# A change to a kernel

A Trainium2 kernel in raw Bass. Each change is traced through the code before it is run; then its result is given, and at the end why.

## The kernel

This version passes the check below. Parts that the changes do not touch are left out, as marked.

~~~python
from contextlib import ExitStack
import concourse.bass as bass
from concourse import mybir
f32 = mybir.dt.float32
i32 = mybir.dt.int32
ALU = mybir.AluOpType
ACT = mybir.ActivationFunctionType
AX = mybir.AxisListType
P = 128
BIG = 1e30
LN_EPS = 1e-5
BN_EPS = 1e-5
# ... lines 13 to 15 left out
GT = 4
RING = 4
CB = 4
class Chain:
    def __init__(self, eng, sem):
        self.eng, self.sem, self.base, self.n = eng, sem, 0, 0
# ... lines 22 to 30 left out
    def one(self, ins):
        self.base += 1
        self.n = self.base
        ins.then_inc(self.sem, 1)
        self.eng.wait_ge(self.sem, self.n)
def build(nc, x, src, dst, edge_attr, g0_w1, g0_b1, g0_w2, g0_b2, g0_eps, g1_w1, g1_b1, g1_w2, g1_b2,
          g1_gamma, g1_beta, g2_wl, g2_wr, g2_att, g2_bias, g3_w, g3_b, g3_wln, out):
    N = x.shape[0]
    E = src.shape[0]
    ITERS = -(-E // (P * GT * RING))
    GROUPS = ITERS * RING
    T = GROUPS * GT
    NB = -(-N // P)
    CHUNKS = -(-(NB + 1) // CB)
    NBP = CHUNKS * CB
    NW = NBP * P
    CHAINS = 32
# ... lines 48 to 54 left out
    with ctx:
        def sb(name, shape, dt=f32):
            return ctx.enter_context(nc.sbuf_tensor(name, shape, dt))
        def sem(name):
            return ctx.enter_context(nc.semaphore(name))
# ... lines 60 to 66 left out
        sorted_x = dram("sorted_x", [NW, P])
        dst_line = dram("dst_line", [T * P + 2], i32)
        X = sb("X", [P, NBP, P])
        H = sb("H", [P, NBP, P])
        HT = sb("HT", [P, NW + 4])
        AD = sb("AD", [P, 2, NW + 4])
        ACC, DEG = AD[:, 0, :], AD[:, 1, :]
        SRC = sb("SRC", [P, T])
        LD = sb("LD", [P, T])
        WIN = sb("WIN", [1, T], i32)
        GWIN = sb("GWIN", [1, GROUPS], i32)
        spread = sb("spread", [1, GROUPS])
        away = sb("away", [1, T])
        EA = sb("EA", [P, RING * GT, P])
        G = sb("G", [P, RING * GT, P])
        MSG = sb("MSG", [P, 2 * GT, P])
        OH = sb("OH", [P, RING * GT, P])
        OHT = OH[:, 2 * GT:4 * GT, :]
        EL = sb("EL", [P, T, HEADS])
        IDX = sb("IDX", [P, RING * GT], i32)
        ident = sb("ident", [P, P])
        iota_row = sb("iota_row", [P, P])
        ones = sb("ones", [P, P])
        W = {n: sb("w_" + n, [P, P]) for n in ("g0_1", "g0_2", "g1_1", "g1_2", "g3", "ln_raw", "ln")}
# ... lines 91 to 97 stand in the diff
        SD, RS, NM = (sb(n, [P, NBP]) for n in ("SD", "RS", "NM"))
        consts = sb("consts", [P, 2])
        small = sb("small", [P, 8])
        carry_rows = sb("carry_rows", [1, 2 * P])
        carry = sb("carry", [1, HEADS, CHAINS + 1])
        ends = sb("ends", [1, 2], i32)
        flag = sb("flag", [1, 2], i32)
        LABEL = sb("LABEL", [P, NBP], i32)
        PS = ctx.enter_context(nc.psum_tensor("PS", [P, 8, GT * P], f32))
        S, F = HT[:, 0:SL], HT[:, SL:2 * SL]
        NEW = ACC[:, 0:SL + 1]
        KEEP = ACC[:, SL + 1:2 * SL + 2]
        assert 2 * SL + 2 <= NW + 4
        raw = G[:].bitcast(i32)
        assert TG * 2 <= RING * GT
        dst_raw, src_raw = raw[:, 0:TG, :], raw[:, TG:2 * TG, :]
        dst_f, src_f = EA[:, 0:TG, :], EA[:, TG:2 * TG, :]
        loc_f = MSG[:, 0:TG, :]
        next_raw, badly = H[:, 0:TG, :].bitcast(i32), H[:, TG:2 * TG, :]
        flat = lambda buf: buf[:].rearrange("p b f -> p (b f)")
        HITS, PROD = flat(X), flat(H)
        PLACE, NEWID, NODE = ACC[:, 0:NW], HT[:, 0:NW], DEG[:, 0:NW]
        lower = OH[:, 0, :]
        x_stage, pair, ea_stage = OH[:, 1, :], small[:, 0:2], EA[:, RING * GT - 1, :]
        sorted_in = flat(H)[:, 0:TG * P * 2].rearrange("p (g f two) -> p g f two", f=P, two=2)
        assert E % P > 1 and 2 * TG < RING * GT and 2 * TG <= NBP
        B01, B02, B11, B3, GAM, BET, E1, ATT = range(8)
        s_pre = sem("constants_ready")
        s_w = sem("weights_loaded")
# ... lines 127 to 130 left out
        s_ix = sem("edge_tables_ready")
        s_line = sem("dst_line_written")
        s_chain = sem("vector_step_done")
        s_achain = sem("scalar_step_done")
# ... lines 135 to 140 stand in the diff
        s_bva = sem("batch_variance_ready")
        s_dsd = sem("degree_roots_ready")
        s_ln = sem("norm_scales_ready")
        s_h = sem("h_ready")
        s_tab = sem("table_written")
        s_tp = sem("h_transposed")
        s_acc0 = sem("accumulator_started")
        s_ht = sem("ht_ready")
# ... lines 149 to 158 left out
        s_add = sem("tile_added")
# ... lines 160 to 191 left out
        s_out = sem("output_written")
# ... lines 193 to 232 left out
        def chunks(eng, body):
            with eng.Fori(0, CHUNKS // 2) as j:
                body(2 * j, 0)
                body(2 * j + 1, 1)
            body(CHUNKS - 1, 0)
# ... lines 238 to 240 left out
        def nodes(buf, c):
            return buf[:, bass.ds(c * CB, CB), :]
        def wide(buf, c):
            return buf[:, bass.ds(c * (CB * P), CB * P)]
# ... lines 245 to 251 left out
        tail_slot = FULL - (ITERS - 1) * RING * GT
        def ea_before(q):
            return 16 * ITERS + (16 if q == tail_slot // GT else 0)
# ... lines 255 to 258 left out
        def _(sp):
            def edges(view, ap, n):
# ... lines 261 to 264 left out
                sp.dma_start(view[last:last + 1, full, 0:n - FULL * P], ap[FULL * P:n].unsqueeze(0)).then_inc(s_raw, 16)
            sp.wait_ge(s_pre, 1)
# ... lines 267 to 269 left out
            sp.dma_start(X[:, 0:NB - 1, :], x[0:(NB - 1) * P, :].rearrange("(b p) f -> p b f", p=P)).then_inc(s_x, 16)
            sp.dma_start(X[0:REST, NB - 1, :], x[(NB - 1) * P:N, :]).then_inc(s_x, 16)
            for name, ap in (("g0_1", g0_w1), ("g0_2", g0_w2), ("g1_1", g1_w1), ("g1_2", g1_w2), ("g3", g3_w), ("ln_raw", g3_wln)):
                sp.dma_start(W[name][:], ap).then_inc(s_w, 16)
            sp.dma_start(WLR[:, 0:P], g2_wl).then_inc(s_w, 16)
            sp.dma_start(WLR[:, P:2 * P], g2_wr).then_inc(s_w, 16)
            for c, ap in ((B01, g0_b1), (B02, g1_b2), (B11, g1_b1), (B3, g3_b), (GAM, g1_gamma), (BET, g1_beta)):
                sp.dma_start(cols[:, c:c + 1], ap.unsqueeze(1)).then_inc(s_w, 16)
# ... lines 278 to 284 stand in the diff
                        (view[0:T - whole * P, whole], ap[whole * P * P:T * P].rearrange("(p f) -> p f", f=P)))
            sp.wait_ge(s_flag, 1)
            with sp.If(disordered(sp) != 0):
                sp.wait_ge(s_sxs, 1)
                with sp.Fori(0, FULL) as t:
                    sp.wait_ge(s_sew, t * 16)
                    sp.dma_start(ea_stage, edge_attr[bass.ds(t * P, P), :]).then_inc(s_sea, 16)
# ... lines 292 to 296 left out
                sp.wait_ge(s_sxw, NBP * 16)
                sp.dma_start(X[:], sorted_x.rearrange("(b p) f -> p b f", p=P)).then_inc(s_sld, 16)
                whole = T // P
                sp.dma_start(sorted_in[:, 0:whole].rearrange("p g f two -> p g (f two)"),
                             sorted_pairs[0:whole * P * P, :].rearrange("(g p f) two -> p g (f two)", p=P, f=P)).then_inc(s_sld, 16)
                sp.dma_start(sorted_in[0:T - whole * P, whole].rearrange("p f two -> p (f two)"),
                             sorted_pairs[whole * P * P:T * P, :].rearrange("(p f) two -> p (f two)", f=P)).then_inc(s_sld, 16)
# ... lines 304 to 306 left out
            sp.dma_start(dst_line[0:1].unsqueeze(0), ends[:, 0:1]).then_inc(s_line, 16)
            sp.dma_start(dst_line[T * P + 1:T * P + 2].unsqueeze(0), ends[:, 1:2]).then_inc(s_line, 16)
            def store_table(n, count):
                view = table[n].rearrange("(b p) f -> p b f", p=P)
                def one(c, _):
                    sp.wait_ge(s_h, c + (CHUNKS * count + 1))
                    sp.dma_start(view[:, bass.ds(c * CB, CB), :], nodes(H, c)).then_inc(s_tab, 16)
                chunks(sp, one)
            store_table(0, 0)
            def load_layer0(rows_of_edges):
                ea_view = rows_of_edges[0:FULL * P, :].rearrange("(t p) f -> p t f", p=P)
                def load_ea(i, q, tiles=GT):
                    sp.wait_ge(s_msg, i * RING + (q + 1))
                    sp.dma_start(EA[:, q * GT:q * GT + tiles, :], ea_view[:, bass.ds(i * (RING * GT) + q * GT, tiles), :]).then_inc(s_ea[q], 16)
# ... lines 321 to 341 left out
            def store_lr(c, par):
                sp.wait_ge(s_lrc, c + 1)
                sp.dma_start(hl_view[:, bass.ds(c * CB, CB), :], EA[:, par * CB:(par + 1) * CB, :]).then_inc(s_lrt[par], 16)
                sp.dma_start(hr_view[:, bass.ds(c * CB, CB), :], G[:, par * CB:(par + 1) * CB, :]).then_inc(s_lrt[par], 16)
# ... lines 346 to 348 left out
            def load_windows(starts, q, grouped):
                for k in range(1 if grouped else GT):
                    sp.dma_start(EA[:, q * GT + k, :], hl_table[bass.ds(starts[q if grouped else q * GT + k], P), :]).then_inc(s_win[q], 16)
            def keep_xj(i, q):
                sp.wait_ge(s_gath[q], i * (16 * GT) + 16 * GT * (GA * ITERS + 1))
                sp.dma_start(xj_store[bass.ds(i * RING + q, 1), :, :].rearrange("a p f -> p (a f)"),
                             G[:, q * GT:(q + 1) * GT, :].rearrange("p k f -> p (k f)")).then_inc(s_xj[q], 16)
            def attention_loads(grouped):
# ... lines 357 to 359 left out
                with sp.Fori(0, ITERS - 1) as i:
# ... lines 361 to 365 left out
                for q in range(RING):
                    keep_xj(ITERS - 1, q)
            either(sp, attention_loads)
            sp.wait_ge(s_zz, GROUPS)
            def load_xj(i, q):
                sp.wait_ge(s_msg, i * RING + (GROUPS + q + 1))
                sp.dma_start(EA[:, q * GT:(q + 1) * GT, :].rearrange("p k f -> p (k f)"),
                             xj_store[bass.ds(i * RING + q, 1), :, :].rearrange("a p f -> p (a f)")).then_inc(s_ea[q], 16)
            for q in range(RING):
                sp.wait_ge(s_xj[q], 16 * ITERS)
            with sp.Fori(0, ITERS) as i:
                for q in range(RING):
                    load_xj(i, q)
            g3_view = table[3].rearrange("(b p) f -> p b f", p=P)
            def store_g3(c, par):
# ... lines 381 to 388 stand in the diff
                    sp.dma_start(out[bass.ds(b * P, n), :], G[0:n, 0, :]).then_inc(s_out, 16)
                with sp.Fori(0, NB - 1) as b:
                    put_back(b, P)
# ... lines 392 to 400 stand in the diff
            nc.gpsimd.memset(src_raw, 0)
# ... lines 402 to 419 stand in the diff
                nc.gpsimd.affine_select(out=lower, in_=ones[:], compare_op=ALU.is_gt, fill=0.0, base=0,
                                        pattern=[[1, P]], channel_multiplier=-1).then_inc(s_scon, 1)
                with pool.Fori(0, NBP) as b:
                    pool.wait_ge(s_sxs, b + 1)
                    settle(pool)
                    nc.gpsimd.indirect_dma_start(sorted_x, bass.IndirectOffsetOnAxis(IDX[:, 0:1], 0), x_stage, None).then_inc(s_sxw, 16)
                def place_pairs(t):
                    pool.wait_ge(s_sst, t + 1)
                    settle(pool)
                    nc.gpsimd.indirect_dma_start(sorted_pairs, bass.IndirectOffsetOnAxis(IDX[:, 0:1], 0), pair, None).then_inc(s_spw, 16)
                def place_rows(t):
                    pool.wait_ge(s_sea, t * 16 + 16)
                    settle(pool)
                    nc.gpsimd.indirect_dma_start(sorted_ea, bass.IndirectOffsetOnAxis(IDX[:, 0:1], 0), ea_stage, None).then_inc(s_sew, 16)
                with pool.Fori(0, FULL + 1) as t:
# ... lines 435 to 441 left out
            def gather(n, before, ready):
                for s, value in ready:
                    pool.wait_ge(s, value)
                with pool.Fori(0, ITERS) as i:
                    for q in range(RING):
# ... lines 447 to 449 left out
                        for k in range(GT):
                            slot = q * GT + k
                            nc.gpsimd.indirect_dma_start(
                                G[:, slot, :], None, table[n],
                                bass.IndirectOffsetOnAxis(IDX[:, slot:slot + 1], 0)).then_inc(s_gath[q], 16)
# ... lines 455 to 461 left out
            nc.gpsimd.memset(ACC, 0.0).then_inc(s_az, 1)
            for q in range(RING):
                pool.wait_ge(s_xj[q], 16 * ITERS)
# ... lines 465 to 474 left out
            with pool.If(disordered(pool) != 0):
                pool.wait_ge(s_us, 16)
                with pool.Fori(0, NB) as b:
                    pool.wait_ge(s_ui, b + 1)
                    pool.wait_ge(s_out, b * 16)
                    settle(pool)
                    nc.gpsimd.indirect_dma_start(G[:, 0, :], None, sorted_x, bass.IndirectOffsetOnAxis(IDX[:, 0:1], 0)).then_inc(s_ug, 16)
                pool.wait_ge(s_ug, NB * 16)
        @block.scalar
        def _(act):
            chain = Chain(act, s_achain)
            act.sem_inc(s_el, CREDIT)
            def indices(n, i, q):
                act.wait_ge(s_gath[q], i * (16 * GT) + 16 * GT * n * ITERS)
                nc.scalar.copy(IDX[:, q * GT:(q + 1) * GT], SRC[:, bass.ds(i * (RING * GT) + q * GT, GT)]).then_inc(s_idx, 1)
# ... lines 490 to 502 left out
            def norm_rows(n, before=lambda c, par: None):
# ... lines 504 to 506 left out
                def deviations(u, size):
                    act.wait_ge(s_var, u + (n * UNITS + 1))
                    nc.scalar.activation(blocks(SD, u, size), MVS[:, bass.ds(u * (2 * CB), size * CB), 1], ACT.Sqrt,
                                         bias=consts[:, 0:1]).then_inc(s_sd, 1)
                def rows_of(u, size):
                    act.wait_ge(s_ln, u + (n * UNITS + 1))
                    for k in range(size * CB):
                        at = u * (2 * CB) + k
                        last = nc.scalar.activation(
                            H[:, bass.ds(at, 1), :].rearrange("p a f -> p (a f)"),
                            X[:, bass.ds(at, 1), :].rearrange("p a f -> p (a f)"),
                            ACT.Relu, bias=NM[:, bass.ds(at, 1)], scale=RS[:, bass.ds(at, 1)])
                        if k % CB == CB - 1:
                            last.then_inc(s_h, 1)
# ... lines 521 to 525 left out
                with act.Fori(1, UNITS - 2) as u:
                    prepare(u + 1, 2)
                    deviations(u, 2)
                    rows_of(u - 1, 2)
                prepare(UNITS - 1, 1)
                deviations(UNITS - 2, 2)
                rows_of(UNITS - 3, 2)
# ... lines 533 to 548 stand in the diff
                act.wait_ge(s_msg, i * RING + (CREDIT + q + 1))
                m = MSG[:, (q % 2) * GT:(q % 2 + 1) * GT, :]
# ... lines 551 to 571 stand in the diff
                               PS[:, 4 + 2 * par:6 + 2 * par, :].rearrange("p b (s w f) -> p b w s f", s=2, w=2)[:, :, 0])
                nc.scalar.copy(G[:, par * CB:(par + 1) * CB, :].rearrange("p (b s) f -> p b s f", s=2),
                               PS[:, 4 + 2 * par:6 + 2 * par, :].rearrange("p b (s w f) -> p b w s f", s=2, w=2)[:, :, 1]).then_inc(s_lrc, 1)
            stage_lr(0, 0)
            stage_lr(1, 1)
            with act.Fori(1, CHUNKS // 2) as j:
                for par in range(2):
                    act.wait_ge(s_lrt[par], j * 32)
# ... lines 580 to 585 stand in the diff
                nc.scalar.copy(OHT[:, b * GT:(b + 1) * GT, :].rearrange("p k f -> p (k f)"), PS[:, b, :]).then_inc(s_oht, 1)
            def copy_logits(i, q):
                b = q % 2
                act.wait_ge(s_lg, i * RING + (q + 1))
                nc.scalar.copy(EL[:, bass.ds(i * (RING * GT) + q * GT, GT), :],
                               PS[:, 4 + b, 0:GT * HEADS].rearrange("p (k h) -> p k h", h=HEADS)).then_inc(s_el, 1)
            def attend(i, q):
                if q < RING - 1:
                    copy_oht(i, q + 1)
                elif not isinstance(i, int) or i < ITERS - 1:
# ... lines 596 to 598 left out
                nc.scalar.mul(MSG[:, b * GT:(b + 1) * GT, :].rearrange("p k f -> p (k f)"), PS[:, 2 + b, :], SLOPE).then_inc(s_sl, 1)
                if q > 0:
                    copy_logits(i, q - 1)
                elif not isinstance(i, int) or i > 0:
# ... lines 603 to 605 left out
            copy_logits(ITERS - 1, RING - 1)
            for n, g in enumerate(range(0, SEG, GT)):
                w = min(GT, SEG - g)
                act.wait_ge(s_sc, n + 1)
                nc.scalar.copy(S[:, g * P:(g + w) * P], PS[:, n % 2, 0:w * P]).then_inc(s_scc, 1)
# ... lines 611 to 613 left out
            def stage_g3(c, par):
                nc.scalar.copy(G[:, par * CB:(par + 1) * CB, :].rearrange("p k f -> p (k f)"), PS[:, 4 + par, :]).then_inc(s_lrc, 1)
                nc.scalar.copy(wide(ACC, c), PS[:, 6 + par, :]).then_inc(s_ht, 1)
# ... lines 617 to 628 left out
            def hidden3(c, par):
                act.wait_ge(s_dv, c + 1)
                nc.scalar.activation(MSG[:, par * GT:(par + 1) * GT, :], MSG[:, par * GT:(par + 1) * GT, :],
                                     ACT.Relu, bias=cols[:, B3:B3 + 1]).then_inc(s_z, 1)
            chunks(act, hidden3)
        @block.vector
        def _(dve):
            chain = Chain(dve, s_chain)
# ... lines 637 to 651 left out
            nc.vector.tensor_reduce(small[:, 6:7], badly.rearrange("p g f -> p (g f)"), AX.X, ALU.max).then_inc(s_bad, 1)
# ... lines 653 to 669 left out
            with dve.If(disordered(dve) != 0):
# ... lines 671 to 703 left out
                step.one(nc.vector.scalar_tensor_tensor(NEWID, NEWID, small[:, 0:1], PROD, ALU.add, ALU.add))
                step.one(nc.vector.tensor_copy(NEWID[:, N:NW], NODE[:, N:NW]))
                step.one(nc.vector.tensor_tensor(H[:], NEWID.rearrange("p (b f) -> p b f", f=P),
                                                 ident[:].unsqueeze(1).to_broadcast([P, NBP, P]), ALU.mult))
                step.one(nc.vector.tensor_reduce(SD[:], H[:], AX.X, ALU.add))
                step.one(nc.vector.tensor_copy(LABEL[:], SD[:]))
                with dve.Fori(0, NBP) as b:
                    dve.wait_ge(s_sxw, b * 16)
                    nc.vector.tensor_copy(IDX[:, 0:1], LABEL[:, bass.ds(b, 1)])
                    nc.vector.tensor_copy(x_stage.unsqueeze(1), X[:, bass.ds(b, 1), :]).then_inc(s_sxs, 1)
                dve.wait_ge(s_sxw, NBP * 16)
                with dve.Fori(0, T) as t:
                    step.at(t, 8)
                    hits(HITS, LD, t).then_inc(s_soh, 1)
                    for c in range(CHUNKS):
                        cols_c = slice(c * CB * P, (c + 1) * CB * P)
                        dve.wait_ge(s_sp, t * CHUNKS + (c + 1))
                        nc.vector.tensor_tensor(PROD[:, cols_c], PLACE[:, cols_c], PS[:, 2 * (c % 2), :], ALU.add)
                        nc.vector.tensor_tensor(PLACE[:, cols_c], PLACE[:, cols_c], PS[:, 2 * (c % 2) + 1, :], ALU.add).then_inc(s_sq, 1)
                    dve.wait_ge(s_sq, t * CHUNKS + (CHUNKS + 2))
                    step.link(nc.vector.tensor_tensor(PROD, PROD, HITS, ALU.mult))
                    step.link(nc.vector.tensor_reduce(small[:, 2:3], PROD, AX.X, ALU.add))
                    dve.wait_ge(s_spw, t * 16)
                    chosen(pair[:, 1:2], NEWID, t)
                    step.link(hits(HITS, SRC, t))
                    chosen(pair[:, 0:1], NEWID, t)
# ... lines 730 to 737 stand in the diff
                dve.wait_ge(s_sld, 16 * 3)
                nc.vector.tensor_copy(src_f, sorted_in[:, :, :, 0])
                nc.vector.tensor_copy(dst_raw, sorted_in[:, :, :, 1])
# ... lines 741 to 745 left out
            def group_windows(grouped):
                if grouped:
                    dve.wait_ge(s_awp, 1)
                    nc.vector.tensor_tensor(LD[:], LD[:], PS[:, 4:6, :].rearrange("p b f -> p (b f)")[:, 0:T], ALU.add).then_inc(s_awd, 1)
                    dve.wait_ge(s_awd, 1)
                else:
# ... lines 752 to 758 stand in the diff
            chain.one(last)
            dve.wait_ge(s_tp0, 2)
            chain.one(nc.vector.tensor_copy(W["ln"][:], PS[:, 6, 0:P]))
            nc.vector.memset(small[:, 7:8], 0.0).then_inc(s_ix, 1)
            def norm(n, layer=None):
                bank = 4 if layer == 1 else 6
                def statistics(u, size):
                    chain.at(u, 2)
                    if layer is not None:
                        for par in range(size):
                            dve.wait_ge(s_m2, 2 * u + (par + layer * CHUNKS + 1))
                            xc = nodes(X, 2 * u + par).rearrange("p b f -> p (b f)")
                            nc.vector.tensor_tensor(xc, xc, PS[:, bank + par, :], ALU.add).then_inc(s_rows, 1)
                        dve.wait_ge(s_rows, 2 * u + (size + layer * CHUNKS))
                    settle(dve)
                    for k in range(size * CB):
                        last = nc.vector.bn_stats(ST[:, k, :], X[:, bass.ds(u * (2 * CB) + k, 1), :].rearrange("p a f -> p (a f)"))
                    chain.link(last)
# ... lines 777 to 779 left out
                    chain.link(last)
                    nc.vector.tensor_copy(MVS[:, bass.ds(u * (2 * CB), size * CB), :], MV[:, 0:size * CB, :]).then_inc(s_var, 1)
                def scales(u, size):
                    done = u + (n * UNITS + 1)
                    dve.wait_ge(s_sd, done)
                    nc.vector.reciprocal(blocks(RS, u, size), blocks(SD, u, size)).then_inc(s_rs, 1)
# ... lines 786 to 798 left out
            def start0(c, par):
                dve.wait_ge(s_tp, c + 1)
                nc.vector.tensor_scalar(wide(ACC, c), PS[:, par, :], cols[:, E1:E1 + 1], None, ALU.mult).then_inc(s_acc0, 1)
# ... lines 802 to 806 left out
            def add(i, q, a, starts, grouped, degrees=False):
# ... lines 808 to 810 left out
                if grouped:
                    dve.wait_ge(s_add, first + (a * T + GT * CREDIT))
                    if degrees:
                        w = AD[:, :, bass.ds(starts[q], P)]
                        nc.vector.tensor_tensor(w, w, PS[:, 2 * b:2 * b + 2, 0:P], ALU.add).then_inc(s_add, GT)
                    else:
                        w = ACC[:, bass.ds(starts[q], P)]
                        nc.vector.tensor_tensor(w, w, PS[:, 2 * b, 0:P], ALU.add).then_inc(s_add, GT)
                    return
                for k in range(GT):
                    dve.wait_ge(s_add, first + (a * T + GT * CREDIT + k))
                    if degrees:
                        w = AD[:, :, bass.ds(starts[q * GT + k], P)]
                        nc.vector.tensor_tensor(w, w, PS[:, 2 * b:2 * b + 2, k * P:(k + 1) * P], ALU.add).then_inc(s_add, 1)
                    else:
                        w = ACC[:, bass.ds(starts[q * GT + k], P)]
                        nc.vector.tensor_tensor(w, w, PS[:, 2 * b, k * P:(k + 1) * P], ALU.add).then_inc(s_add, 1)
            def turns(produce, consume, lead=1, windows=True):
                def all_turns(grouped):
# ... lines 830 to 832 left out
                    with dve.Fori(0, ITERS - 1) as i:
# ... lines 834 to 837 left out
                    here = starts(ITERS - 1)
                    for q in range(RING):
                        if q + lead < RING:
                            produce(ITERS - 1, q + lead)
                        consume(ITERS - 1, q, here, grouped)
                if windows:
                    either(dve, all_turns)
                else:
# ... lines 846 to 851 stand in the diff
                dve.wait_ge(s_gath[q], i * (16 * GT) + 16 * GT)
                extra = 16 if q == (tail_slot // GT) and isinstance(i, int) and i == ITERS - 1 else 0
                dve.wait_ge(s_ea[q], i * 16 + (16 + extra))
                nc.vector.tensor_tensor(MSG[:, b * GT:(b + 1) * GT, :], G[:, q * GT:(q + 1) * GT, :],
                                        EA[:, q * GT:(q + 1) * GT, :], ALU.add).then_inc(s_msg, 1)
# ... lines 857 to 866 stand in the diff
            turns(produce1, lambda i, q, starts, grouped: add(i, q, A1, starts, grouped, degrees=True), 2)
            for c in range(CHUNKS):
                n0 = c * CB * P
                w = min(CB * P, N - n0)
                dve.wait_ge(s_y, c + 1)
                last = nc.vector.bn_stats(ST[:, c, :], ACC[:, n0:n0 + w])
            chain.one(last)
            chain.one(nc.vector.bn_aggr(small[:, 0:2], ST[:, 0:CHUNKS, :].rearrange("p c s -> p (c s)")))
            nc.vector.tensor_scalar(small[:, 4:5], small[:, 1:2], BN_EPS, None, ALU.add).then_inc(s_bva, 1)
            dve.wait_ge(s_bsd, 1)
            chain.one(nc.vector.reciprocal(small[:, 4:5], small[:, 4:5]))
            chain.one(nc.vector.tensor_tensor(small[:, 2:3], small[:, 4:5], cols[:, GAM:GAM + 1], ALU.mult))
# ... lines 879 to 891 stand in the diff
            def leaky(i, q, *_):
                b = q % 2
# ... lines 894 to 899 stand in the diff
            nc.vector.tensor_copy(F.rearrange("p (g h j) -> p g h j", g=SEG, h=HEADS), el_view).then_inc(s_sort, 1)
            dve.wait_ge(s_scc, -(-SEG // GT))
            resolved = [0]
            local = H[:, 0:SEG, :].rearrange("p b f -> p (b f)")
            def scan(gate, data, join, outward, backward, initial):
                turn = (lambda ap: ap[:, ::-1]) if backward else (lambda ap: ap)
                chain.one(nc.vector.tensor_tensor_scan(turn(local), turn(gate), turn(data), initial, outward, join))
                end = local[:, 0:1] if backward else local[:, SL - 1:SL]
                nc.vector.tensor_copy(small[:, 0:1], end)
                nc.vector.tensor_reduce(small[:, 1:2], gate, AX.X, ALU.min).then_inc(s_cr, 1)
# ... lines 910 to 912 left out
                chain.one(nc.vector.tensor_copy(carry_rows[:], PS[0:1, 6, 0:2 * P]))
                for h in range(HEADS):
                    data_h = carry_rows[0:1, h * CHAINS:(h + 1) * CHAINS]
                    gate_h = carry_rows[0:1, P + h * CHAINS:P + (h + 1) * CHAINS]
                    to = carry[0:1, h, 0:CHAINS] if backward else carry[0:1, h, 1:CHAINS + 1]
                    last = nc.vector.tensor_tensor_scan(turn(to), turn(gate_h), turn(data_h), initial, outward, join)
                chain.one(last)
# ... lines 920 to 922 left out
                chain.one(nc.vector.tensor_copy(small[:, 2:3], PS[:, 7, 0:1]))
# ... lines 924 to 927 left out
            finish(F, *scan(behind, S, ALU.max, ALU.add, False, -BIG))
            finish(F, *scan(ahead, F, ALU.max, ALU.add, True, -BIG))
            nc.vector.tensor_tensor(S, S, F, ALU.subtract).then_inc(s_sub, 1)
            dve.wait_ge(s_exp, 1)
            finish(F, *scan(KEEP[:, 0:SL], S, ALU.add, ALU.mult, False, 0.0))
            finish(F, *scan(ahead, F, ALU.max, ALU.add, True, -BIG))
            chain.one(nc.vector.tensor_scalar(F, F, 1e-16, None, ALU.max))
            chain.one(nc.vector.reciprocal(F, F))
# ... lines 936 to 945 left out
            turns(message_b, lambda i, q, starts, grouped: add(i, q, AB, starts, grouped), 2)
            norm(3, 2)
            def scale3(c, par):
                dve.wait_ge(s_tp, c + (3 * CHUNKS + 1))
                nc.vector.tensor_tensor(wide(HT, c), PS[:, par, :], wide(DEG, c), ALU.mult).then_inc(s_acc0, 1)
            chunks(dve, scale3)
# ... lines 952 to 958 stand in the diff
                nc.vector.tensor_tensor(MSG[:, par * GT:(par + 1) * GT, :].rearrange("p k f -> p (k f)"),
                                        wide(ACC, c), wide(DEG, c), ALU.mult).then_inc(s_dv, 1)
# ... lines 961 to 972 stand in the diff
                    dve.wait_ge(s_ug, b * 16)
                    nc.vector.tensor_copy(IDX[:, 0:1], LABEL[:, bass.ds(b, 1)]).then_inc(s_ui, 1)
# ... lines 975 to 981 stand in the diff
                    bank, off = divmod(g * P, GT * P)
                    nc.tensor.transpose(PS[:, bank, off:off + P], src_f[:, g, :], ident[:])
                    nc.tensor.transpose(PS[:, 2 + bank, off:off + P], loc_f[:, g, :], ident[:])
                    last = nc.tensor.transpose(PS[0:1, 4 + bank, off:off + P], dst_f[:, g, 0:1], ident[:])
# ... lines 986 to 988 left out
            nc.tensor.transpose(PS[0:1, 7, 0:P], small[:, 6:7], ident[:]).then_inc(s_badt, 1)
            pe.wait_ge(s_flag, 1)
            with pe.If(disordered(pe) != 0):
                for g in range(TG):
                    bank, off = divmod(g * P, GT * P)
                    last = nc.tensor.transpose(PS[:, 4 + bank, off:off + P], dst_f[:, g, :], ident[:])
                last.then_inc(s_sdst, 1)
                pe.wait_ge(s_shits, 1)
                for c in range(CHUNKS):
                    if c >= 2:
                        pe.wait_ge(s_scc2, c - 1)
                    nc.tensor.matmul(PS[:, c % 2, :], ones[:], PLACE[:, c * CB * P:(c + 1) * CB * P], start=True, stop=True).then_inc(s_scnt, 1)
                pe.wait_ge(s_scc2, CHUNKS)
                with pe.Fori(0, T) as t:
                    pe.wait_ge(s_soh, t + 1)
                    for c in range(CHUNKS):
# ... lines 1005 to 1007 left out
                        nc.tensor.matmul(PS[:, 2 * (c % 2) + 1, :], ones[:], chunk, start=True, stop=True).then_inc(s_sp, 1)
# ... lines 1009 to 1018 left out
            pe.wait_ge(s_w, 16 * 18)
            nc.tensor.transpose(PS[:, 6, 0:P], W["ln_raw"][:], ident[:]).then_inc(s_tp0, 1)
            pe.wait_ge(s_ix, 2)
            def block_of(buf, c, k):
                at = (c * CB + k) * P
                return buf[:, at:at + P]
            def transpose_h(n, taken, per):
                for c in range(CHUNKS):
                    pe.wait_ge(s_h, n * CHUNKS + c + 1)
                    if c >= 2:
                        for s, before in taken:
                            pe.wait_ge(s, before + c - 1)
                    for k in range(CB):
                        last = nc.tensor.transpose(PS[:, c % 2, k * P:(k + 1) * P], H[:, c * CB + k, :], ident[:])
                    last.then_inc(s_tp, 1)
            def aggregate(a, ready, degrees=False, rows_of=lambda q: (MSG, (q % 2) * GT)):
                def all_turns(grouped):
                    with pe.Fori(0, ITERS) as i:
                        for q in range(RING):
# ... lines 1038 to 1041 left out
                            for k in range(GT):
                                to = slice(0, P) if grouped else slice(k * P, (k + 1) * P)
                                first, final = not grouped or k == 0, not grouped or k == GT - 1
                                last = nc.tensor.matmul(PS[:, 2 * b, to], buf[:, at + k, :], OH[:, q * GT + k, :], start=first, stop=final)
                                if degrees:
                                    last = nc.tensor.matmul(PS[:, 2 * b + 1, to], ones[:], OH[:, q * GT + k, :], start=first, stop=final)
# ... lines 1048 to 1051 left out
            transpose_h(0, [(s_acc0, 0)], 1)
            pe.wait_ge(s_acc0, CHUNKS)
# ... lines 1054 to 1056 left out
            aggregate(A0, ready0)
            def perceptron_in(n, w):
                def one(c):
                    if c >= 2:
# ... lines 1061 to 1069 stand in the diff
            for c in range(CHUNKS):
                if c + 1 < CHUNKS:
                    first(c + 1)
# ... lines 1073 to 1086 stand in the diff
            aggregate(A1, ready1, True, lambda q: (G, q * GT))
            pe.wait_ge(s_add, added(2 * GROUPS - 1))
            first = perceptron_in(1, "g1_1")
            first(0)
            for c in range(CHUNKS):
# ... lines 1092 to 1096 left out
                nc.tensor.matmul(PS[:, 6 + c % 2, :], W["g1_2"][:], MSG[:, (c % 2) * GT:(c % 2 + 1) * GT, :].rearrange("p k f -> p (k f)"),
                                 start=True, stop=True).then_inc(s_yp, 1)
            for c in range(CHUNKS):
                pe.wait_ge(s_bn, c + 1)
                if c >= 2:
# ... lines 1102 to 1113 stand in the diff
                    last = nc.tensor.matmul(PS[:, 4 + 2 * (c % 2) + k // 2, (k % 2) * 2 * P:(k % 2 + 1) * 2 * P],
                                            block_of(HT, c, k), WLR[:], start=True, stop=True)
                last.then_inc(s_lrp, 1)
            pe.wait_ge(s_lrc, CHUNKS)
            def flip(i, q):
                b = q % 2
                ohs(2, i, q)
                if not (isinstance(i, int) and i * RING + q < 2):
                    pe.wait_ge(s_oht, i * RING + (q + 1 - 2))
                for k in range(GT):
                    last = nc.tensor.transpose(PS[:, b, k * P:(k + 1) * P], OH[:, b * GT + k, :], ident[:])
                last.then_inc(s_ohtp, 1)
            def sums(i, q, grouped):
# ... lines 1127 to 1130 left out
                pe.wait_ge(s_gath[q], i * (16 * GT) + 16 * GT * (GA * ITERS + 1))
                if not (isinstance(i, int) and i * RING + q < 2):
# ... lines 1133 to 1136 left out
                for k in range(GT):
                    to = PS[:, 2 + b, k * P:(k + 1) * P]
# ... lines 1139 to 1171 left out
            for n, g in enumerate(range(0, SEG, GT)):
                if n >= 2:
                    pe.wait_ge(s_scc, n - 1)
                for k in range(min(GT, SEG - g)):
                    last = nc.tensor.transpose(PS[:, n % 2, k * P:(k + 1) * P], F[:, (g + k) * P:(g + k + 1) * P], ident[:])
                last.then_inc(s_sc, 1)
            for n in range(4):
                pe.wait_ge(s_cr, n + 1)
                nc.tensor.transpose(PS[0:1, 6, 0:P], small[:, 0:1], ident[:])
                nc.tensor.transpose(PS[0:1, 6, P:2 * P], small[:, 1:2], ident[:]).then_inc(s_crt, 1)
                pe.wait_ge(s_ci, n + 1)
                nc.tensor.transpose(PS[:, 7, 0:1], carry_rows[:, 0:P], ident[0:1, 0:1]).then_inc(s_cit, 1)
            pe.wait_ge(s_al, 1)
            for n, g in enumerate(range(0, SEG, GT)):
                if n >= 2:
                    pe.wait_ge(s_alc, n - 1)
                for k in range(min(GT, SEG - g)):
                    last = nc.tensor.transpose(PS[:, n % 2, k * P:(k + 1) * P], S[:, (g + k) * P:(g + k + 1) * P], ident[:])
# ... lines 1190 to 1192 left out
                ohs(3, i, q)
                pe.wait_ge(s_msg, i * RING + (GROUPS + CREDIT + q + 1))
            aggregate(AB, ready_b, False, lambda q: (G, q * GT))
            pe.wait_ge(s_add, added(3 * GROUPS - 1))
# ... lines 1197 to 1213 stand in the diff
            def ready3(i, q):
                ohs(4, i, q)
                pe.wait_ge(s_gath[q], i * (16 * GT) + 16 * GT * (G3 * ITERS + 1))
            aggregate(A3, ready3, False, lambda q: (G, q * GT))
            for c in range(CHUNKS):
                pe.wait_ge(s_z, 2 * CHUNKS + c + 1)
                if c >= 2:
                    pe.wait_ge(s_x1, c - 1)
                for k in range(CB):
                    last = nc.tensor.matmul(PS[:, 6 + c % 2, k * P:(k + 1) * P], MSG[:, (c % 2) * GT + k, :], W["ln"][:], start=True, stop=True)
# ... lines 1224 to 1243 left out
~~~

## The check

Each version is built for the chip and then run in the instruction-level simulator with its race detector on. The run must end, and the outputs must be finite and agree with the reference within bounds. A version can fail by a data race, a semaphore race, a deadlock, NaN or inf, wrong values, a read of memory that it has not written, or a refusal by the build. The simulator fills memory that was never written with NaN and refuses most reads of bytes that still belong to an earlier tile. The race detector takes semaphore waits and drains, with what follows from them, as order. Queue order serves between TensorE's matmuls and transposes, except in the row-tile case below; on another engine it does not order a compute instruction's write after an earlier compute instruction's read, whatever the distance. It also counts as data races, when nothing orders them, two engines on one PSUM bank and 32-partition quadrant, reads included; two matmuls from different row tiles of one tiling mode into one bank and quadrant; and two Pool instructions in which different Q7 cores both read or both write the same 16 partitions, the cores being counted from each operand's start partition. A wait on an engine's compute instruction covers its earlier compute instructions. Most reads of SBUF or PSUM bytes last written under another tensor's name are refused, padding included.

## Change 1, to the kernel above

~~~diff
--- before.py
+++ after.py
@@ -91,7 +91,7 @@
         WLR = sb("w_lr", [P, 2 * P])
         att4 = sb("att4", [P, HEADS])
         cols = sb("cols", [P, 8])
-        rows = sb("rows", [1, 2, P])
+        rows = sb("rows", [P, 2, P])
         ST = sb("ST", [P, max(2 * CB, CHUNKS), 6])
         MV = sb("MV", [P, 2 * CB, 2])
         MVS = sb("MVS", [P, NBP, 2])
@@ -135,6 +135,7 @@
         s_x1 = sem("rows_updated")
         s_var = sem("variances_ready")
         s_rows = sem("outputs_added")
+        s_deg0 = sem("degrees_cleared")
         s_rs = sem("deviations_inverted")
         s_sd = sem("deviations_ready")
         s_bsd = sem("batch_deviation_ready")
@@ -278,7 +279,7 @@
             sp.dma_start(cols[:, ATT:ATT + 1], g2_att.rearrange("a h f -> (h f) a")).then_inc(s_w, 16)
             sp.dma_start(cols[:, E1:E1 + 1], g0_eps.unsqueeze(0).to_broadcast([P, 1])).then_inc(s_w, 16)
             for c, ap in ((0, g0_b2), (1, g2_bias)):
-                sp.dma_start(rows[:, c, :], ap.unsqueeze(0)).then_inc(s_w, 16)
+                sp.dma_start(rows[:, c, :], ap.unsqueeze(0).to_broadcast([P, P])).then_inc(s_w, 16)
             def by_tile(view, ap):
                 whole = T // P
                 return ((view[:, 0:whole], ap[0:whole * P * P].rearrange("(g p f) -> p g f", p=P, f=P)),
@@ -381,8 +382,8 @@
                 sp.wait_ge(s_lrc, c + (CHUNKS + 1))
                 sp.dma_start(g3_view[:, bass.ds(c * CB, CB), :], G[:, par * CB:(par + 1) * CB, :]).then_inc(s_lrt[par], 16)
             chunks(sp, store_g3)
-            sp.wait_ge(s_x1, CHUNKS)
             with sp.If(disordered(sp) != 0):
+                sp.wait_ge(s_x1, CHUNKS)
                 sp.dma_start(sorted_x.rearrange("(b p) f -> p b f", p=P), X[:]).then_inc(s_us, 16)
                 def put_back(b, n):
                     sp.wait_ge(s_ug, b * 16 + 16)
@@ -392,9 +393,16 @@
                 put_back(NB - 1, REST)
                 sp.wait_ge(s_out, NB * 16)
             with sp.Else():
-                sp.dma_start(out[0:(NB - 1) * P, :].rearrange("(b p) f -> p b f", p=P), X[:, 0:NB - 1, :]).then_inc(s_out, 16)
+                whole = (NB - 1) // CB
+                out_view = out[0:(NB - 1) * P, :].rearrange("(b p) f -> p b f", p=P)
+                with sp.Fori(0, whole) as c:
+                    sp.wait_ge(s_x1, c + 1)
+                    sp.dma_start(out_view[:, bass.ds(c * CB, CB), :], nodes(X, c)).then_inc(s_out, 16)
+                sp.wait_ge(s_x1, CHUNKS)
+                if whole * CB < NB - 1:
+                    sp.dma_start(out_view[:, whole * CB:NB - 1, :], X[:, whole * CB:NB - 1, :]).then_inc(s_out, 16)
                 sp.dma_start(out[(NB - 1) * P:N, :], X[0:REST, NB - 1, :]).then_inc(s_out, 16)
-                sp.wait_ge(s_out, 32)
+                sp.wait_ge(s_out, 16 * (whole + (whole * CB < NB - 1) + 1))
         @block.gpsimd
         def _(pool):
             nc.gpsimd.memset(dst_raw, N)
@@ -402,18 +410,17 @@
             nc.gpsimd.memset(next_raw, N)
             nc.gpsimd.memset(ends[:, 0:1], -1)
             nc.gpsimd.memset(ends[:, 1:2], N + 1)
-            nc.gpsimd.memset(X[:, NB - 1:NBP, :], 0.0)
+            nc.gpsimd.memset(X[:, NB - 1:NBP, :], 0.0).then_inc(s_pre, 1)
             nc.gpsimd.memset(ones[:], 1.0)
             nc.gpsimd.memset(consts[:, 0:1], LN_EPS)
             nc.gpsimd.memset(consts[:, 1:2], 1.0)
             nc.gpsimd.memset(att4[:], 0.0)
             nc.gpsimd.iota(iota_row[:], [[1, P]], base=0, channel_multiplier=0, allow_small_or_imprecise_dtypes=True)
-            nc.gpsimd.memset(AD[:], 0.0)
-            nc.gpsimd.memset(HT[:], 0.0)
             nc.gpsimd.memset(ident[:], 0.0).then_inc(s_pre, 1)
-            pool.wait_ge(s_pre, 1)
+            pool.wait_ge(s_pre, 2)
             nc.gpsimd.affine_select(out=ident[:], in_=ident[:], compare_op=ALU.not_equal, fill=1.0, base=0,
                                     pattern=[[-1, P]], channel_multiplier=1).then_inc(s_pre, 1)
+            nc.gpsimd.memset(DEG, 0.0).then_inc(s_deg0, 1)
             pool.wait_ge(s_flag, 1)
             with pool.If(disordered(pool) != 0):
                 nc.gpsimd.iota(NODE, [[1, NW]], base=0, channel_multiplier=0, allow_small_or_imprecise_dtypes=True)
@@ -533,16 +540,16 @@
                 deviations(UNITS - 1, 1)
                 rows_of(UNITS - 2, 2)
                 rows_of(UNITS - 1, 1)
-            def copy_ht(n):
+            def copy_transposed(n, to, what):
                 def one(c, par):
                     act.wait_ge(s_tp, c + (n * CHUNKS + 1))
-                    nc.scalar.copy(wide(HT, c), PS[:, par, :]).then_inc(s_ht, 1)
+                    nc.scalar.copy(wide(to, c), PS[:, par, :]).then_inc(what, 1)
                 chunks(act, one)
             def hidden_chunk(n, bias, c, par):
                 act.wait_ge(s_m1, c + (n * CHUNKS + 1))
                 nc.scalar.activation(MSG[:, par * GT:(par + 1) * GT, :].rearrange("p k f -> p (k f)"), PS[:, 4 + par, :],
                                      ACT.Relu, bias=cols[:, bias:bias + 1]).then_inc(s_z, 1)
-            act.wait_ge(s_pre, 2)
+            act.wait_ge(s_pre, 3)
             norm_rows(0)
             act.wait_ge(s_ix, 2)
             def rectify(i, q):
@@ -551,21 +558,24 @@
                 nc.scalar.activation(m, m, ACT.Relu).then_inc(s_relu, 1)
             turns(G0, rectify)
             norm_rows(1, lambda c, par: hidden_chunk(0, B01, c, par))
-            copy_ht(1)
+            copy_transposed(1, ACC, s_acc0)
             turns(G1, lambda i, q: None)
             def output1(c, par):
-                hidden_chunk(1, B11, c, par)
                 act.wait_ge(s_yp, c + 1)
                 nc.scalar.activation(wide(ACC, c), PS[:, 6 + par, :], ACT.Identity, bias=cols[:, B02:B02 + 1]).then_inc(s_y, 1)
-            chunks(act, output1)
+            hidden_chunk(1, B11, 0, 0)
+            with act.Fori(0, CHUNKS // 2) as j:
+                for par in range(2):
+                    hidden_chunk(1, B11, 2 * j + (par + 1), 1 - par)
+                    output1(2 * j + par, par)
+            output1(CHUNKS - 1, 0)
             act.wait_ge(s_bva, 1)
             nc.scalar.activation(small[:, 4:5], small[:, 4:5], ACT.Sqrt).then_inc(s_bsd, 1)
-            nc.scalar.activation(DEG, DEG, ACT.Sqrt, bias=consts[:, 1:2]).then_inc(s_dsd, 1)
             act.wait_ge(s_bns, 1)
             def batch_norm(c, _):
                 nc.scalar.activation(wide(ACC, c), wide(ACC, c), ACT.Identity, bias=small[:, 3:4], scale=small[:, 2:3]).then_inc(s_bn, 1)
             norm_rows(2, batch_norm)
-            copy_ht(2)
+            copy_transposed(2, HT, s_ht)
             def stage_lr(c, par):
                 act.wait_ge(s_lrp, c + 1)
                 nc.scalar.copy(EA[:, par * CB:(par + 1) * CB, :].rearrange("p (b s) f -> p b s f", s=2),
@@ -580,6 +590,7 @@
                     stage_lr(2 * j + par, par)
             act.wait_ge(s_lrt[0], CHUNKS // 2 * 32)
             stage_lr(CHUNKS - 1, 0)
+            nc.scalar.activation(DEG, DEG, ACT.Sqrt, bias=consts[:, 1:2]).then_inc(s_dsd, 1)
             def copy_oht(i, q):
                 b = q % 2
                 act.wait_ge(s_ohtp, i * RING + (q + 1))
@@ -730,8 +741,7 @@
                     step.link(nc.vector.tensor_copy(IDX[:, 0:1], small[:, 2:3]))
                     nc.vector.memset(small[:, 3:4], 0.0).then_inc(s_sst, 1)
                 step.done(T, 8)
-                nc.vector.memset(AD[:], 0.0)
-                nc.vector.memset(HT[:], 0.0)
+                nc.vector.memset(DEG, 0.0)
                 nc.vector.memset(H[:], 0.0)
                 step.one(nc.vector.memset(X[:], 0.0))
                 nc.vector.memset(small[:, 3:4], 0.0).then_inc(s_scl, 1)
@@ -752,7 +762,7 @@
                     dve.sem_inc(s_awd, 1)
             either(dve, group_windows)
             dve.wait_ge(s_w, 16 * 18)
-            dve.wait_ge(s_pre, 2)
+            dve.wait_ge(s_pre, 3)
             chain.one(nc.vector.tensor_scalar(cols[:, E1:E1 + 1], cols[:, E1:E1 + 1], 1.0, None, ALU.add))
             for h in range(HEADS):
                 last = nc.vector.tensor_copy(att4[h * HF:(h + 1) * HF, h:h + 1], cols[h * HF:(h + 1) * HF, ATT:ATT + 1])
@@ -846,6 +856,10 @@
                     all_turns(False)
             def multiplied(i, q, a, back):
                 dve.wait_ge(s_mm, mm(i * RING + (q - back + a * GROUPS)))
+            def add_bias(n):
+                dve.wait_ge(s_h, (2 * n + 1) * CHUNKS)
+                nc.vector.tensor_tensor(X[:], X[:], rows[:, n:n + 1, :].to_broadcast([P, NBP, P]), ALU.add)
+            add_bias(0)
             def message0(i, q):
                 b = q % 2
                 multiplied(i, q, A0, 2)
@@ -857,10 +871,9 @@
                 onehot(i, q, q)
             turns(message0, lambda i, q, starts, grouped: add(i, q, A0, starts, grouped))
             norm(1, 0)
-            def start1(c, _):
-                dve.wait_ge(s_ht, c + 1)
-                nc.vector.tensor_copy(wide(ACC, c), wide(HT, c)).then_inc(s_acc0, 1)
-            chunks(dve, start1)
+            dve.wait_ge(s_h, 2 * CHUNKS)
+            nc.vector.tensor_tensor(X[:], X[:], H[:], ALU.add)
+            dve.wait_ge(s_deg0, 1)
             def produce1(i, q):
                 multiplied(i, q, A1, RING)
                 onehot(i, q, q)
@@ -879,13 +892,14 @@
             chain.one(nc.vector.tensor_tensor(small[:, 5:6], small[:, 0:1], small[:, 2:3], ALU.mult))
             nc.vector.tensor_tensor(small[:, 3:4], cols[:, BET:BET + 1], small[:, 5:6], ALU.subtract).then_inc(s_bns, 1)
             norm(2, 1)
-            dve.wait_ge(s_dsd, 1)
-            chain.one(nc.vector.reciprocal(DEG, DEG))
             dve.wait_ge(s_seg, 16 * 2 * HEADS)
             new_i, keep_i = NEW.bitcast(i32), KEEP.bitcast(i32)
             chain.one(nc.vector.tensor_tensor(NEW, new_i, keep_i, ALU.not_equal))
             chain.one(nc.vector.tensor_scalar(KEEP, NEW, -1.0, 1.0, ALU.mult, ALU.add))
             chain.one(nc.vector.tensor_scalar(NEW, NEW, -BIG, None, ALU.mult))
+            add_bias(1)
+            ROOTS = -(-NW // ITERS)
+            assert ROOTS * (ITERS - 1) < NW
             def produce_a(i, q):
                 dve.wait_ge(s_ohtp, i * RING + (q + 1 - 2)) if (isinstance(i, int) and i * RING + q >= 2) or not isinstance(i, int) else None
                 onehot(i, q, q % 2)
@@ -894,6 +908,11 @@
                 dve.wait_ge(s_sl, i * RING + (q + 1))
                 m = MSG[:, b * GT:(b + 1) * GT, :].rearrange("p k f -> p (k f)")
                 nc.vector.tensor_tensor(m, m, PS[:, 2 + b, :], ALU.max).then_inc(s_lk, 1)
+                if q == 0:
+                    n = NW - ROOTS * (ITERS - 1) if isinstance(i, int) and i == ITERS - 1 else ROOTS
+                    some = DEG[:, bass.ds(i * ROOTS, n)]
+                    nc.vector.reciprocal(some, some)
+            dve.wait_ge(s_dsd, 1)
             turns(produce_a, leaky, 2, windows=False)
             el_view = EL[:].rearrange("p (j g) h -> p g h j", g=SEG)
             dve.wait_ge(s_el, GROUPS + CREDIT)
@@ -952,7 +971,7 @@
             def produce3(i, q):
                 multiplied(i, q, A3, RING)
                 onehot(i, q, q)
-            dve.wait_ge(s_ht, 3 * CHUNKS)
+            dve.wait_ge(s_ht, 2 * CHUNKS)
             turns(produce3, lambda i, q, starts, grouped: add(i, q, A3, starts, grouped), 2)
             dve.wait_ge(s_add, added(4 * GROUPS - 1))
             def times_dinv(c, par):
@@ -961,12 +980,16 @@
             links = 1
             def last_rows(c, par):
                 chain.at(c, links)
-                times_dinv(c, par)
                 dve.wait_ge(s_m2, c + (3 * CHUNKS + 1))
                 h, xr = (nodes(v, c).rearrange("p b f -> p (b f)") for v in (H, X))
                 chain.link(nc.vector.tensor_tensor(h, h, PS[:, 6 + par, :], ALU.add))
                 nc.vector.scalar_tensor_tensor(xr, h, 0.0, xr, ALU.max, ALU.add).then_inc(s_x1, 1)
-            chunks(dve, last_rows)
+            times_dinv(0, 0)
+            with dve.Fori(0, CHUNKS // 2) as j:
+                for par in range(2):
+                    times_dinv(2 * j + (par + 1), 1 - par)
+                    last_rows(2 * j + par, par)
+            last_rows(CHUNKS - 1, 0)
             chain.done(CHUNKS, links)
             with dve.If(disordered(dve) != 0):
                 with dve.Fori(0, NB) as b:
@@ -975,7 +998,7 @@
         @block.tensor
         def _(pe):
             pe.sem_inc(s_mm, CREDIT)
-            pe.wait_ge(s_pre, 2)
+            pe.wait_ge(s_pre, 3)
             pe.wait_ge(s_f, 1)
             def transpose_edges():
                 for g in range(TG):
@@ -1061,9 +1084,6 @@
                         pe.wait_ge(s_z, n * CHUNKS + c - 1)
                     nc.tensor.matmul(PS[:, 4 + c % 2, :], W[w][:], ACC[:, c * CB * P:(c + 1) * CB * P], start=True, stop=True).then_inc(s_m1, 1)
                 return one
-            def bias_rows(bank, which, stop=False):
-                nc.tensor.matmul(PS[:, bank, :].rearrange("p (k f) -> p k f", f=P), ones[0:1, :], rows[0:1, which, :].unsqueeze(1).to_broadcast([1, CB, P]),
-                                 start=True, stop=stop)
             pe.wait_ge(s_add, added(GROUPS - 1))
             first = perceptron_in(0, "g0_1")
             first(0)
@@ -1073,14 +1093,11 @@
                 pe.wait_ge(s_z, c + 1)
                 if c >= 2:
                     pe.wait_ge(s_rows, c - 1)
-                bias_rows(6 + c % 2, 0)
                 for k in range(CB):
-                    last = nc.tensor.matmul(PS[:, 6 + c % 2, k * P:(k + 1) * P], MSG[:, (c % 2) * GT + k, :], W["g0_2"][:],
-                                            start=False, stop=k == CB - 1)
+                    last = nc.tensor.matmul(PS[:, 6 + c % 2, k * P:(k + 1) * P], MSG[:, (c % 2) * GT + k, :], W["g0_2"][:], start=True, stop=True)
                 last.then_inc(s_m2, 1)
-            transpose_h(1, [(s_ht, 0)], 1)
+            transpose_h(1, [(s_acc0, CHUNKS)], 1)
             pe.wait_ge(s_acc0, 2 * CHUNKS)
-            pe.wait_ge(s_ht, CHUNKS)
             def ready1(i, q):
                 ohs(1, i, q)
                 pe.wait_ge(s_gath[q], i * (16 * GT) + 16 * GT * (G1 * ITERS + 1))
@@ -1102,12 +1119,11 @@
                     pe.wait_ge(s_rows, CHUNKS + c - 1)
                 for k in range(CB):
                     to = PS[:, 4 + c % 2, k * P:(k + 1) * P]
-                    nc.tensor.matmul(to, block_of(ACC, c, k), ident[:], start=True, stop=False)
-                    last = nc.tensor.matmul(to, block_of(HT, c, k), ident[:], start=False, stop=True)
+                    last = nc.tensor.matmul(to, block_of(ACC, c, k), ident[:], start=True, stop=True)
                 last.then_inc(s_m2, 1)
-            transpose_h(2, [(s_ht, CHUNKS)], 1)
+            transpose_h(2, [(s_ht, 0)], 1)
             for c in range(CHUNKS):
-                pe.wait_ge(s_ht, CHUNKS + c + 1)
+                pe.wait_ge(s_ht, c + 1)
                 if c >= 2:
                     pe.wait_ge(s_lrc, c - 1)
                 for k in range(CB):
@@ -1197,17 +1213,16 @@
             for c in range(CHUNKS):
                 if c >= 2:
                     pe.wait_ge(s_rows, 2 * CHUNKS + c - 1)
-                bias_rows(6 + c % 2, 1)
                 for k in range(CB):
                     to = PS[:, 6 + c % 2, k * P:(k + 1) * P]
-                    last = nc.tensor.matmul(to, block_of(ACC, c, k), ident[:], start=False, stop=k == CB - 1)
+                    last = nc.tensor.matmul(to, block_of(ACC, c, k), ident[:], start=True, stop=True)
                 last.then_inc(s_m2, 1)
             transpose_h(3, [(s_acc0, 2 * CHUNKS)], 1)
             for c in range(CHUNKS):
                 pe.wait_ge(s_acc0, 2 * CHUNKS + c + 1)
                 if c >= 2:
                     pe.wait_ge(s_lrc, CHUNKS + c - 1)
-                    pe.wait_ge(s_ht, 2 * CHUNKS + c - 1)
+                    pe.wait_ge(s_ht, CHUNKS + c - 1)
                 for k in range(CB):
                     nc.tensor.matmul(PS[:, 4 + c % 2, k * P:(k + 1) * P], block_of(HT, c, k), W["g3"][:], start=True, stop=True)
                 nc.tensor.matmul(PS[:, 6 + c % 2, :], W["g3"][:], HT[:, c * CB * P:(c + 1) * CB * P], start=True, stop=True).then_inc(s_lrp, 1)
~~~

### Trace

1. Hunks in order.
- a. `rows` grows to `[P, 2, P]`, loaded by broadcast DMA.
- b. New semaphore `s_deg0`.
- c. SP: `s_x1` wait moves into the branches; output stored per chunk.
- d. Pool: `X` pad memset increments `s_pre`; `AD` and `HT` memsets removed; `memset(DEG)` added; `s_pre` waits go 2 to 3.
- e. ACT: layer 1 transposes are copied to `ACC` on `s_acc0`; `output1` pipelined; `Sqrt` of `DEG` moves after `stage_lr`.
- f. DVE disordered branch: clears `DEG` in place of `AD` and `HT`.
- g. DVE: `add_bias(0)`, `X += H` in place of `start1`, `add_bias(1)`, sliced reciprocal in `leaky`, `s_ht` constant, pipelined `times_dinv`.
- h. PE: `bias_rows` and the `HT` identity matmul removed, all `start=True, stop=True`, `s_ht` constants lowered by CHUNKS.

2. `rows`. The load copies the form `to_broadcast([P, 1])` used for `g0_eps`, with a contiguous last dim of 128 floats. The DMA count is unchanged, so `16 * 18` stands. DVE waits on it before `add_bias`. The Trainium skill, page SBUF — State Buffer, gives the space as per partition, and the row is still 2 × 128 × 4 = 1024 bytes.

3. `s_pre`. Increments: `X` memset gives 1, `ident` memset 2, `affine_select` 3. SP's `wait_ge(s_pre, 1)` now follows the `X` memset, which covers the earlier `dst_raw`, `src_raw`, `next_raw` and `ends` memsets. SP's later loads go to `X`, `W`, `cols`, `rows`, none of which Pool writes afterwards. All three increments come from one engine, so each value has one source.

4. Is memory left unwritten once `memset(AD)` and `memset(HT)` go? `start0` writes `ACC[0:NW]` for all chunks. Windows `ACC[:, ds(start, P)]` start at most near N, and NBP ≥ NB + 1 keeps N + P ≤ NW. `HT[0:NW]` is first written by `copy_transposed(2, HT, s_ht)` and read after `s_ht`. `S`, `F` are written by copies before the scans. `DEG` includes its 4 pad columns in the memset, and `Sqrt` reads the whole. The declared window bounds sit in left-out lines.

5. `memset(DEG)` on Pool against later users. DVE waits `s_deg0` before the degree adds. Pool's `iota(NODE)` writes `DEG[0:NW]` again inside the disordered branch. That branch only executes when `disordered` is not 0; the inputs are not printed.

6. Counts. `s_acc0`: `start0` CHUNKS, ACT copy CHUNKS, `scale3` CHUNKS. PE waits `CHUNKS + c - 1`, `2 * CHUNKS`, `2 * CHUNKS + c + 1` match. `s_ht`: layer 2 copy gives 1..CHUNKS, `stage_g3` gives CHUNKS+1..2·CHUNKS, matching `c + 1`, `CHUNKS + c - 1`, `2 * CHUNKS`. `s_out`: `whole` stores, an optional remainder, the last block, matching the final wait. Chunk c is stored after `s_x1 ≥ c + 1`.

7. ACT writes `wide(ACC, c)` after `s_tp ≥ CHUNKS + c + 1`. The earlier reader is PE's `perceptron_in(0)` matmul, which precedes that transpose on TensorE, so the wait covers it. DVE's degree adds read `ACC` after `s_mm`, and PE waits `s_acc0 ≥ 2 * CHUNKS` before aggregating. Ordered.

8. `add_bias(0)`: wait `s_h ≥ CHUNKS` covers ACT's reads of `X` in `rows_of`. DVE's own `bn_stats` reads are covered by `chain.link`. The write has no increment. The next DVE access is `tensor_tensor(xc, xc, PS...)` in `norm(1, 0)`. Between them `message0` increments `s_msg`, ACT and PE follow, and `add` waits `s_add` on DVE's own later instructions. The order closes.

9. `X += H` after `s_h ≥ 2 * CHUNKS`. Value: X + bias + BN output + h, the same sum as the removed `HT` matmul. The next write of `H` is ACT's `rows_of` for n = 2, behind `s_ln`, a later DVE instruction. `add_bias(1)` waits `3 * CHUNKS`, after the n = 2 reads, and `H` is already computed, so the bias lands on the residual only. Values agree.

10. Pipelined `output1`, ACT order: hidden 0, hidden 1, out 0, hidden 2, out 1, and so on; CHUNKS is odd by `chunks`. Hidden c writes `MSG` slot c%2, last read by PE's `s_yp` matmul c−2. Hidden 2 follows out 0, which waited `s_yp ≥ 1`. Covered. Deadlock? Hidden c+1 needs `s_m1` for c+1 before out c. PE issues `first(c + 1)` needing `s_z ≥ CHUNKS + c`, hidden c−1, which is done. Lines 1092 to 1096 are left out; the layer 0 loop shows `first(c + 1)` ahead of the second matmul.

11. Pipelined `times_dinv`. Trip c+1 writes `MSG` slot (c+1)%2, read by PE matmul c−1 and by `hidden3` c−1. `last_rows(c - 1)` waited `s_m2` for c−1 just before. `times_dinv(1)` writes slot 1 with no `s_m2` wait; its earlier readers (layer 2 `leaky` and logits) lie behind `s_add` waits. PE's `s_x1 ≥ c - 1` is met. No cycle.

12. Moved `Sqrt(DEG)`. The degree adds precede it through `s_bva`. DVE waits `s_dsd` before `turns(produce_a, ...)`. ACT reaches it after `stage_lr(CHUNKS - 1)`, which needs PE and SP only. Is DVE needed by `stage_lr`? PE needs `s_ht` and `s_lrc`, both ACT's. DVE's preceding `s_seg` wait depends on left-out lines but already followed `s_dsd`-free work.

13. Sliced reciprocal. Slices `[i·ROOTS, (i+1)·ROOTS)` for i < ITERS−1 and the remainder for the last cover `[0, NW)` once, disjointly. `windows=False` calls `all_turns(False)` once. `consume(ITERS - 1, ...)` passes an int. Readers `scale3` and `times_dinv` take `wide(DEG, c)` within NW, after many `chain.one` waits. The assert holds unless rounding is large: it needs ROOTS·(ITERS−1) < NW, true when NW exceeds about ITERS². N and E are not printed. The slice adds a register offset `i * ROOTS` in a loop on DVE; `statistics` uses the same form.

14. PSUM groups. Each block matmul with `start=True` clears its bank's bits and overwrites its own columns. The Trainium skill, page PSUM — Partial Sum Buffer, states that data of other columns stays, so single matmuls packed in a bank are sound. Bank reuse waits on `s_rows` remain.

15. Pool's `memset(ACC)` on `s_az` overlaps `NEW`/`KEEP`; its waits are in left-out lines and unchanged. `s_seg` DMAs into `NEW`, `KEEP` likewise sit in left-out lines. `DEG` is the other half of `AD`, disjoint.

16. No fault follows from the printed lines outside the disordered branch. The riskiest new access is the unsignalled `X` write in `add_bias`, closed by DVE's later `s_add` waits; next are pad columns left unwritten and left-out waits on `s_ht` or `s_pre`. The forecast is a pass, with a race the likeliest alternative.

Verdict before the run: it passes the check (chance of passing: 62 in 100).

### Result

The version passed the check.

## Why change 1 passed

A near version failed with a data race:

~~~text
RaceCondition: Single-core race (core 0)
READ(AD) without proper synchronization with prior op WRITE(AD) which is Pool instruction #19, but this READ is only synchronized with Pool instructions through #18.
Prior Instruction I-984 :  PL Memset out=[dt.float32@AD_set+6660:[[13320, 128], [1, 6660]]] mode=Const constant=0 
Current Instruction I-4677 : DVE TensorTensor out=[dt.float32@AD_set:R[DVE_tmp_4680][[13320, 128], [6660, 2], [1, 128]]] in=[dt.float32@AD_set:R[DVE_tmp_4680][[13320, 128], [6660, 2], [1, 128]], dt.float32@PS_set:[[4096, 128], [512, 2], [1, 128]]] op=AluOpType.add  update:S[tile_added]+=4
~~~

From that version to this one:

~~~diff
--- before.py
+++ after.py
@@ -136,4 +136,5 @@
         s_var = sem("variances_ready")
         s_rows = sem("outputs_added")
+        s_deg0 = sem("degrees_cleared")
         s_rs = sem("deviations_inverted")
         s_sd = sem("deviations_ready")
@@ -420,5 +421,5 @@
             nc.gpsimd.affine_select(out=ident[:], in_=ident[:], compare_op=ALU.not_equal, fill=1.0, base=0,
                                     pattern=[[-1, P]], channel_multiplier=1).then_inc(s_pre, 1)
-            nc.gpsimd.memset(DEG, 0.0)
+            nc.gpsimd.memset(DEG, 0.0).then_inc(s_deg0, 1)
             pool.wait_ge(s_flag, 1)
             with pool.If(disordered(pool) != 0):
@@ -873,4 +874,5 @@
             dve.wait_ge(s_h, 2 * CHUNKS)
             nc.vector.tensor_tensor(X[:], X[:], H[:], ALU.add)
+            dve.wait_ge(s_deg0, 1)
             def produce1(i, q):
                 multiplied(i, q, A1, RING)
~~~

The exposed place is the clearing of `DEG`. In the earlier kernel `nc.gpsimd.memset(AD[:], 0.0)` stood before the `ident` memset, so DVE's `s_pre` wait covered it. The change puts `memset(DEG, 0.0)` after the `affine_select` that carries the last `s_pre` increment, so `dve.wait_ge(s_pre, 3)` no longer reaches it.

The near version's message shows this. I-984 writes 6660 elements at `AD_set+6660` in rows of 13320, which is `DEG = AD[:, 1, :]`. I-4677 reads both halves of `AD` and updates `tile_added` by 4, which is the grouped degree add on `AD[:, :, bass.ds(starts[q], P)]` ending in `then_inc(s_add, GT)`. The read is ordered only through Pool #18, likely the `affine_select`, and the memset is #19. The `s_gath` waits on gathers that Pool issues later did not order it.

The passing version adds `.then_inc(s_deg0, 1)` to the memset and `dve.wait_ge(s_deg0, 1)` before the layer 1 `turns`, and that wait orders the pair.

The deciding rule comes from the message: a wait on an engine's compute instruction covers its compute instructions only up to that one. The Trainium skill, page Trainium Architecture — The Big Picture, agrees that engines synchronize only through semaphores. Neither version was run on a chip: not run.

The trace in hindsight. Step 5 decided it: "DVE waits `s_deg0` before the degree adds". Step 16 ranked the `add_bias` write as riskiest, while the race that the near run shows is on `DEG`.

Step 12 is false in "already followed `s_dsd`-free work": the earlier kernel had `dve.wait_ge(s_dsd, 1)` and the reciprocal directly before the `s_seg` wait. Step 4's "first written by `copy_transposed(2, HT, s_ht)`" holds only outside the disordered branch, which writes `NEWID`, a view of `HT`. Step 1d is wrong for Pool, whose own `s_pre` wait goes from 1 to 2; those of ACT, DVE and PE go from 2 to 3. Step 3's list of SP's later loads is incomplete: the printed `load_ea` and `load_xj` also write `EA`.

Steps 4, 7, 8, 9, 10, 12 and 15 rested on left-out lines. The pass settles the assert, the pad columns and deadlock on the path taken.

To carry over. When an initialising memset moves past the instruction that carries its engine's last "ready" increment, find the first reader on another engine and check that it waits, directly or through another engine's wait, on an increment attached to that memset or to a later compute instruction or drain of the same engine; the completion of a DMA issued later by that engine did not serve here.
